# A change to a kernel

A Trainium2 kernel in Tile. Each change is traced through the code before it is run; then its result is given, and at the end why.

## The kernel

This version passes the check below.

~~~python
from contextlib import ExitStack
import concourse.bass as bass
import concourse.tile as tile
from concourse import mybir
from concourse.masks import make_identity
from concourse._compat import with_exitstack
F32 = mybir.dt.float32
AF = mybir.ActivationFunctionType
ALU = mybir.AluOpType
AX = mybir.AxisListType
PSUM = bass.MemoryType.PSUM
DRAM = bass.MemoryType.DRAM
P = 128
DIM = 256
INNER = 384
NST = 8
RANK = 48
KD = DIM // P
KI = INNER // P
KF = 2 * DIM // P
VBUF = 5
EBUF = 7
ROWS = 8
TOK = 512
CK = DIM // 8
EPS = 1e-5
SHARE = 1.2
RATE = 7.2
_VECS = [
    ("norm_g", KD), ("norm_b", KD), ("norm2_g", KD), ("norm2_b", KD), ("fuse_b1", KF),
    ("dt_b_f", KI), ("dt_b_b", KI), ("D_f", KI), ("D_b", KI), ("gate", KI),
    ("A_f", KI * NST), ("A_b", KI * NST), ("dw", KI * 9), ("bh", KD), ("bf", 1), ("bg", 1), ("gamma", 1),
]
_AT, _n = {}, 0
for _k, _w in _VECS:
    _AT[_k] = (_n, _n + _w)
    _n += _w
NVEC = _n
@with_exitstack
def block_then_attention_kernel(
    ctx: ExitStack,
    tc: tile.TileContext,
    x: bass.AP,
    vecs: bass.AP,
    rows: bass.AP,
    w_in: bass.AP,
    w_x: bass.AP,
    w_dt: bass.AP,
    w_pw: bass.AP,
    w_out: bass.AP,
    w1: bass.AP,
    w2: bass.AP,
    w_f: bass.AP,
    w_g: bass.AP,
    w_h: bass.AP,
    w_o: bass.AP,
    out: bass.AP,
):
    nc = tc.nc
    B, H, W, _ = x.shape
    NBLK = H // ROWS
    N = H * W
    const = ctx.enter_context(tc.tile_pool(name="const", bufs=1))
    dram = ctx.enter_context(tc.tile_pool(name="dram", bufs=1, space=DRAM))
    x1d = [dram.tile([P, 4 * DIM], F32, name=f"x1d{i}") for i in range(B * NBLK)]
    fgd = [dram.tile([P, TOK], F32, name=f"fgd{i}") for i in range(B * NBLK)]
    vod = [dram.tile([P, 4 * (DIM + 1)], F32, name=f"vod{i}") for i in range(B * NBLK)]
    ident = const.tile([P, P], F32, name="ident")
    make_identity(nc, ident)
    vec = const.tile([P, NVEC], F32, name="vec")
    nc.sync.dma_start(out=vec, in_=vecs)
    row = const.tile([P, DIM], F32, name="row")
    nc.scalar.dma_start(out=row, in_=rows[:, 0, :])
    def v(name, i=0, n=1):
        a = _AT[name][0] + i
        return vec[:, a : a + n]
    xv = x.rearrange("b (i wr t2) (wc t1) c -> b i t2 wr wc (t1 c)", t2=2, wr=ROWS // 2, t1=2)
    ov = out.rearrange("b (i wr t2) (wc t1) c -> b i t2 wr wc (t1 c)", t2=2, wr=ROWS // 2, t1=2)
    wp = ctx.enter_context(tc.tile_pool(name="w", bufs=1))
    win = wp.tile([P, KD, 2 * INNER], F32, name="win")
    nc.sync.dma_start(out=win, in_=w_in.rearrange("(k p) f -> p k f", p=P))
    wx = wp.tile([P, KI, P], F32, name="wx")
    nc.scalar.dma_start(out=wx, in_=w_x.rearrange("(k p) f -> p k f", p=P))
    wdt = wp.tile([P, INNER], F32, name="wdt")
    nc.scalar.dma_start(out=wdt, in_=w_dt)
    wpw = wp.tile([P, KI, INNER], F32, name="wpw")
    nc.sync.dma_start(out=wpw, in_=w_pw.rearrange("(k p) f -> p k f", p=P))
    wout = wp.tile([P, KI, DIM], F32, name="wout")
    nc.scalar.dma_start(out=wout, in_=w_out.rearrange("(k p) f -> p k f", p=P))
    wf1 = wp.tile([P, KD, 2 * DIM], F32, name="wf1")
    nc.sync.dma_start(out=wf1, in_=w1.rearrange("(k p) f -> p k f", p=P))
    wf2 = wp.tile([P, KF, DIM], F32, name="wf2")
    nc.scalar.dma_start(out=wf2, in_=w2.rearrange("(k p) f -> p k f", p=P))
    wfg = wp.tile([P, KD, P], F32, name="w_fg")
    for h, src in enumerate((w_f, w_g)):
        nc.scalar.dma_start(
            out=wfg[:, :, 64 * h : 64 * h + 64],
            in_=src.rearrange("(k p) f -> p k f", p=P)[:, :, 64 * h : 64 * h + 64],
        )
    one = ctx.enter_context(tc.tile_pool(name="one", bufs=1))
    two = ctx.enter_context(tc.tile_pool(name="two", bufs=2))
    three = ctx.enter_context(tc.tile_pool(name="three", bufs=3))
    st = ctx.enter_context(tc.tile_pool(name="st", bufs=4))
    vp = ctx.enter_context(tc.tile_pool(name="vp", bufs=VBUF))
    ep = ctx.enter_context(tc.tile_pool(name="ep", bufs=EBUF))
    ps = ctx.enter_context(tc.tile_pool(name="ps", bufs=3, space=PSUM))
    pss = ctx.enter_context(tc.tile_pool(name="pss", bufs=1, space=PSUM))
    pso = ctx.enter_context(tc.tile_pool(name="pso", bufs=1, space=PSUM))
    NKC = N // P
    QB = 256
    NQ = N // P
    NI = NKC // 4
    def bank():
        return ps.tile([P, TOK], F32, tag="ps", name="bank")
    def behind(ins, last):
        if last is not None:
            tc.add_manual_dep(
                ins.ins, last.ins.name,
                mybir.DependencyInfo(mybir.DependencyClass.NoSync, mybir.DependencyReason.DATA), reason="side by side",
            )
        return ins
    turn = [0]
    def aside(shape=(P, TOK)):
        i = turn[0]
        turn[0] = (i + 1) % 4
        return pss.tile(list(shape), F32, tag=f"q{i}", name=f"q{i}")
    def four():
        return [
            pss.tile([P, TOK], F32, tag=f"q{i}", name=f"q{i}") for i in ((turn[0] - 1 - r) % 4 for r in range(4))
        ]
    b_in = wp.tile([P, 2 * KI], F32, name="b_in")
    b_f1 = wp.tile([P, KF], F32, name="b_f1")
    for wt, vb, vg, bt, nf in (
        (win, "norm_b", "norm_g", b_in, 2 * KI),
        (wf1, "norm2_b", "norm2_g", b_f1, KF),
    ):
        pb = bank()
        for f in range(nf):
            for k in range(KD):
                nc.tensor.matmul(
                    pb[:, f : f + 1], lhsT=wt[:, k, f * P : (f + 1) * P], rhs=v(vb, k),
                    start=(k == 0), stop=(k == KD - 1),
                )
        if bt is b_in:
            nc.vector.tensor_copy(bt, pb[:, :nf])
        else:
            nc.vector.tensor_tensor(bt, pb[:, :nf], v("fuse_b1", 0, KF), ALU.add)
        for k in range(KD):
            nc.vector.tensor_scalar(wt[:, k, :], wt[:, k, :], v(vg, k), None, ALU.mult)
    a_sc = wp.tile([P, 2, KI * NST], F32, name="a_sc")
    for d, name in enumerate(("A_f", "A_b")):
        nc.scalar.activation(a_sc[:, d, :], v(name, 0, KI * NST), AF.Exp)
    nc.vector.tensor_scalar(a_sc, a_sc, -1.0, None, ALU.mult)
    dsum = wp.tile([P, KI], F32, name="dsum")
    nc.vector.tensor_tensor(dsum, v("D_f", 0, KI), v("D_b", 0, KI), ALU.add)
    alpha = wp.tile([P, KI], F32, name="alpha")
    nc.scalar.activation(alpha, v("gate", 0, KI), AF.Sigmoid)
    half_a = wp.tile([P, KI], F32, name="half_a")
    nc.vector.tensor_scalar(half_a, alpha, 0.5, None, ALU.mult)
    one_a = wp.tile([P, KI], F32, name="one_a")
    nc.vector.tensor_scalar(one_a, alpha, -1.0, 1.0, ALU.mult, ALU.add)
    b_fg = wp.tile([P, 1], F32, name="b_fg")
    nc.vector.tensor_copy(b_fg[:64, :], v("bf")[:64, :])
    nc.vector.tensor_copy(b_fg[64:, :], v("bg")[64:, :])
    mhalf = wp.tile([P, 4], F32, name="mhalf")
    nc.gpsimd.memset(mhalf, -0.5)
    wv = wp.tile([P, KD, DIM], F32, name="wv")
    bv = wp.tile([P, DIM], F32, name="bv")
    wh = one.tile([P, KD, DIM], F32, tag="ff", name="wh")
    nc.sync.dma_start(out=wh, in_=w_h.rearrange("(k p) f -> p k f", p=P))
    wo = one.tile([P, KD, DIM], F32, tag="zs", name="wo")
    nc.scalar.dma_start(out=wo, in_=w_o.rearrange("(k p) f -> p k f", p=P))
    whT = one.tile([P, KD, DIM], F32, tag="yz", name="whT")
    for k in range(KD):
        pw = bank()
        for j in range(KD):
            nc.tensor.transpose(pw[:, j * P : (j + 1) * P], wh[:, j, k * P : (k + 1) * P], ident)
        nc.scalar.copy(whT[:, k, :], pw[:, :DIM])
    for j in range(KD):
        pw = bank()
        for k in range(KD):
            nc.tensor.matmul(
                pw[:, :DIM], lhsT=whT[:, k, j * P : (j + 1) * P], rhs=wo[:, k, :],
                start=(k == 0), stop=(k == KD - 1),
            )
        nc.vector.tensor_scalar(wv[:, j, :], pw[:, :DIM], v("gamma"), None, ALU.mult)
    bhw = one.tile([P, KD, P], F32, tag="y", name="bhw")
    for k in range(KD):
        nc.vector.tensor_copy(bhw[:, k, :], v("bh", k).to_broadcast([P, P]))
    pb = bank()
    for k in range(KD):
        nc.tensor.matmul(
            pb[:, :DIM], lhsT=bhw[:, k, :], rhs=wo[:, k, :], start=(k == 0), stop=(k == KD - 1)
        )
    bo = one.tile([P, DIM], F32, tag="norm", name="bo")
    nc.scalar.dma_start(out=bo, in_=rows[:, 1, :])
    nc.vector.tensor_tensor(bv, pb[:, :DIM], bo, ALU.add)
    nc.vector.tensor_scalar(bv, bv, v("gamma"), None, ALU.mult)
    xp = wp.tile([P, KI, ROWS + 2, W + 2], F32, name="xp")
    nc.gpsimd.memset(xp, 0.0)
    dw = wp.tile([P, 9, P], F32, name="dw")
    wide = [ep.tile([P, 2 * TOK], F32, tag="eq", name="wide") for _ in range(2)]
    diags = [dw[:, j, :] for j in range(9)] + [t[:, a : a + P] for t in wide for a in range(0, 2 * TOK, P)]
    for j in range(9 * (KI - 1)):
        nc.vector.tensor_scalar(diags[j], ident, v("dw", j), None, ALU.mult)
    heads, steps, us, merged, gates, keys = {}, {}, {}, {}, {}, {}
    ready = {"head": -1, "halo": -1, "tail": -1}
    def layernorm(dst, src):
        stats = st.tile([P, 4, 6], F32, tag="stats", name="stats")
        mv = st.tile([P, 4, 2], F32, tag="mv", name="mv")
        for t in range(4):
            nc.vector.bn_stats(stats[:, t, :], src[:, t, :])
        for t in range(4):
            nc.vector.bn_aggr(mv[:, t, :], stats[:, t, :])
        ve = st.tile([P, 4], F32, tag="ve", name="ve")
        rstd = st.tile([P, 4], F32, tag="rstd", name="rstd")
        nc.gpsimd.tensor_scalar(ve, mv[:, :, 1], EPS, None, ALU.add)
        nc.gpsimd.tensor_tensor(rstd, ve, mhalf, ALU.pow)
        for t in range(4):
            nc.vector.tensor_scalar(
                dst[:, t, :], src[:, t, :], mv[:, t, 0:1], rstd[:, t : t + 1], ALU.subtract, ALU.mult
            )
    def to_channels(dst, src):
        for k in range(KD):
            pt = aside()
            for t in range(4):
                nc.tensor.transpose(pt[:, t * P : (t + 1) * P], src[:, t, k * P : (k + 1) * P], ident)
            nc.scalar.copy(dst[:, k, :], pt)
            yield 0.44
    def load_rows(dst, at):
        b, i = divmod(at, NBLK)
        for t2 in range(2):
            for wr in range(ROWS // 2):
                nc.sync.dma_start(
                    out=dst[wr * 32 : (wr + 1) * 32, 2 * t2 : 2 * t2 + 2, :].rearrange("p t c -> p (t c)"),
                    in_=xv[b, i, t2, wr],
                )
    def load_head(at):
        xt = one.tile([P, 4, DIM], F32, tag="norm", name="xt")
        load_rows(xt, at)
        heads[at] = xt
    def head(at):
        xt = heads.pop(at)
        layernorm(xt, xt)
        yield 5.0
        xnT = two.tile([P, KD, TOK], F32, tag="xnT", name="xnT")
        yield from to_channels(xnT, xt)
        xc = three.tile([P, KI, TOK], F32, tag="xc", name="xc")
        for f in range(KI):
            pp = aside()
            for k in range(KD):
                nc.tensor.matmul(
                    pp, lhsT=win[:, k, f * P : (f + 1) * P], rhs=xnT[:, k, :],
                    start=(k == 0), stop=(k == KD - 1),
                )
            nc.scalar.activation(xc[:, f, :], pp, AF.Identity, bias=b_in[:, f : f + 1])
            yield 1.72
        heads[at] = xnT, xc
        ready["head"] = at
    def gate(at, whole):
        xnT = heads[at][0]
        zs = one.tile([P, KI, TOK], F32, tag="zs", name="zs")
        for f in range(KI):
            pz = aside()
            for k in range(KD):
                nc.tensor.matmul(
                    pz, lhsT=win[:, k, INNER + f * P : INNER + (f + 1) * P], rhs=xnT[:, k, :],
                    start=(k == 0), stop=(k == KD - 1),
                )
            nc.scalar.activation(zs[:, f, :], pz, AF.Silu, bias=b_in[:, KI + f : KI + f + 1])
            if not whole:
                yield 1.72
        gates[at] = zs
        if whole:
            yield 5.2
    def prepare(at):
        _, xc = heads[at]
        pj = aside()
        for k in range(KI):
            nc.tensor.matmul(pj, lhsT=wx[:, k, :], rhs=xc[:, k, :], start=(k == 0), stop=(k == KI - 1))
        proj = one.tile([P, TOK], F32, tag="proj", name="proj")
        nc.scalar.copy(proj, pj)
        yield 2.58
        pbc = aside((P, 4, 2, 64))
        for t in range(4):
            nc.tensor.transpose(pbc[:, t].rearrange("p d e -> p (d e)"), proj[:, t * P : (t + 1) * P], ident)
        bc = two.tile([P, 4, 2, 2 * NST], F32, tag="bc", name="bc")
        nc.vector.tensor_copy(bc, pbc[:, :, :, RANK:])
        cbn = st.tile([P, 8, NST], F32, tag="cbn", name="cbn")
        bc8 = bc.rearrange("p t d e -> p (t d) e")
        nc.vector.tensor_tensor(cbn, bc8[:, :, :NST], bc8[:, :, NST:], ALU.mult)
        cb = st.tile([P, 8], F32, tag="cb", name="cb")
        nc.vector.tensor_reduce(cb, cbn, AX.X, ALU.add)
        yield 1.1
        dts = [two.tile([P, KI, TOK], F32, tag="dt", name="dt") for _ in range(2)]
        for f in range(KI):
            pds = [aside() for _ in range(2)]
            with tc.high_priority():
                last = None
                for d in range(2):
                    last = behind(
                        nc.tensor.matmul(
                            pds[d], lhsT=wdt[64 * d : 64 * d + RANK, f * P : (f + 1) * P],
                            rhs=proj[64 * d : 64 * d + RANK, :], start=True, stop=True,
                        ),
                        last,
                    )
            for d in range(2):
                nc.scalar.activation(
                    dts[d][:, f, :], pds[d], AF.Silu, bias=v("dt_b_b" if d else "dt_b_f", f)
                )
            if at >= NBLK:
                yield 1.1
        steps[at] = bc, cb, dts, {}
        if at < NBLK:
            yield 3.3
            if at > 0:
                yield from gate(at - 1, True)
        decays(at, 0, 0)
    def decays(at, n, d):
        _, _, dts, es = steps[at]
        e = three.tile([P, KI, 3 * P], F32, tag="e", name="e")
        lo = P * (1 - d)
        for f in range(KI):
            nc.scalar.activation(
                e[:, f, :], dts[d][:, f, lo : lo + 3 * P], AF.Exp,
                scale=a_sc[:, d, f * NST + n : f * NST + n + 1],
            )
        es[d, n] = e
    def inputs(at, d):
        _, xc = heads[at]
        dts = steps[at][2]
        u = two.tile([P, 4, INNER], F32, tag="u", name="u")
        for f in range(KI):
            uT = two.tile([P, TOK], F32, tag="uT", name="uT")
            nc.vector.tensor_tensor(uT, dts[d][:, f, :], xc[:, f, :], ALU.mult)
            pu = bank()
            for t in range(4):
                nc.tensor.transpose(pu[:, t * P : (t + 1) * P], uT[:, t * P : (t + 1) * P], ident)
            nc.scalar.copy(u[:, :, f * P : (f + 1) * P], pu.rearrange("p (t c) -> p t c", t=4))
            yield 1.04
        us[at, d] = u
    def scan(at, ensue):
        bc, cb, dts, es = steps[at]
        if at == 0:
            yield from inputs(at, 0)
        yield from inputs(at, 1)
        decays(at, 0, 1)
        u = us[at, 0], us[at, 1]
        y = one.tile([P, 4, INNER], F32, tag="y", name="y")
        for t in range(4):
            nc.scalar.activation(y[:, t, :], u[0][:, t, :], AF.Copy, scale=cb[:, 2 * t : 2 * t + 1])
        for t in range(4):
            nc.vector.scalar_tensor_tensor(
                y[:, t, :], u[1][:, t, :], cb[:, 2 * t + 1 : 2 * t + 2], y[:, t, :], ALU.mult, ALU.add
            )
            if t % 2:
                yield 1.1
        order = ((0, 1, 2, 3), (3, 2, 1, 0))
        hs = {}
        def place(d, j):
            if at < NBLK and (2 * j + d) % 4 == 3:
                return pso.tile([P, TOK], F32, tag="pso", name="pa")
            return bank()
        def turned(d, j):
            n, k = divmod(j, 3)
            off = (order[d][k + 1] - (1 - d)) * P
            pa = place(d, j)
            for f in range(KI):
                nc.tensor.transpose(pa[:, f * P : (f + 1) * P], es[d, n][:, f, off : off + P], ident)
            return pa
        def decayed(d, j, pa):
            n, k = divmod(j, 3)
            t0 = order[d][k]
            p = three.tile([P, INNER], F32, tag="p", name="p")
            if k == 0:
                nc.vector.scalar_tensor_tensor(
                    p, pa[:, :INNER], bc[:, t0, d, n : n + 1], u[d][:, t0, :], ALU.mult, ALU.mult
                )
            else:
                nc.vector.tensor_tensor(p, pa[:, :INNER], hs[d], ALU.mult)
            return p
        def given(d, j, p):
            n, k = divmod(j, 3)
            t = order[d][k + 1]
            nc.vector.scalar_tensor_tensor(
                y[:, t, :], p, bc[:, t, d, NST + n : NST + n + 1], y[:, t, :], ALU.mult, ALU.add
            )
        def carried(d, j, p):
            n, k = divmod(j, 3)
            if k < 2:
                t = order[d][k + 1]
                hs[d] = three.tile([P, INNER], F32, tag="h", name="h")
                nc.vector.scalar_tensor_tensor(
                    hs[d], u[d][:, t, :], bc[:, t, d, n : n + 1], p, ALU.mult, ALU.add
                )
        early = True
        pas = {}
        if early:
            pas[0, 0] = turned(0, 0)
        for j in range(3 * NST + 1):
            n, k = divmod(j, 3)
            first, second = j < 3 * NST, j > 0
            if early and k == 2 and n + 1 < NST:
                decays(at, n + 1, 1)
            if not early and first and k == 0 and n > 0:
                decays(at, n, 1)
            if first and k == 1 and n + 1 < NST:
                decays(at, n + 1, 0)
            if not early:
                if first:
                    pas[0, j] = turned(0, j)
                if second:
                    pas[1, j - 1] = turned(1, j - 1)
            p0 = decayed(0, j, pas.pop((0, j))) if first else None
            p1 = decayed(1, j - 1, pas.pop((1, j - 1))) if second else None
            if first:
                given(0, j, p0)
                if early:
                    if j + 1 < 3 * NST:
                        pas[0, j + 1] = turned(0, j + 1)
                    pas[1, j] = turned(1, j)
                yield 1.3
                carried(0, j, p0)
            if second:
                carried(1, j - 1, p1)
                given(1, j - 1, p1)
            yield 2.0
            if j == 3 * NST - 4:
                ensue = ensue()
            if j >= 3 * NST - 4:
                for cost in ensue:
                    yield cost
                    if j < 3 * NST and cost > 2.0:
                        break
        merged[at] = y
    def halo(at):
        i = at % NBLK
        xc = heads[at][1]
        if i == 0:
            nc.gpsimd.memset(xp[:, :, 0, :], 0.0)
        else:
            nc.scalar.copy(xp[:, :, 0, :], xp[:, :, ROWS, :])
        for f in range(KI):
            for t2 in range(2):
                nc.scalar.copy(
                    xp[:, f, 1 : ROWS + 1, 1 : W + 1].rearrange(
                        "p (wr t2) (wc t1) -> p t2 t1 wr wc", t2=2, t1=2
                    )[:, t2],
                    xc[:, f, t2 * 256 : (t2 + 1) * 256].rearrange("p (t1 wr wc) -> p t1 wr wc", t1=2, wr=ROWS // 2),
                )
        if i == NBLK - 1:
            nc.gpsimd.memset(xp[:, :, ROWS + 1, :], 0.0)
        else:
            xn = heads[at + 1][1]
            for t1 in range(2):
                nc.scalar.copy(
                    xp[:, :, ROWS + 1, 1 : W + 1].rearrange("p f (wc t1) -> p f t1 wc", t1=2)[:, :, t1],
                    xn[:, :, t1 * P : t1 * P + W // 2],
                )
    def merge(at):
        y = merged.pop(at)
        xc = heads[at][1]
        for f in range(KI):
            py = bank()
            for t in range(4):
                nc.tensor.transpose(py[:, t * P : (t + 1) * P], y[:, t, f * P : (f + 1) * P], ident)
            nc.vector.scalar_tensor_tensor(xc[:, f, :], xc[:, f, :], dsum[:, f : f + 1], py, ALU.mult, ALU.add)
            yield 1.1
        for f in range(KI):
            nc.scalar.activation(xc[:, f, :], xc[:, f, :], AF.Copy, scale=half_a[:, f : f + 1])
    def depthwise(ydw, dense, taps):
        for f in range(KI):
            if f < dense:
                pc = aside()
                for tap in range(taps):
                    dy, dx = divmod(tap, 3)
                    nc.tensor.matmul(
                        pc, lhsT=diags[9 * f + tap], rhs=xp[:, f, dy : dy + ROWS, dx : dx + W],
                        start=(tap == 0), stop=(tap == taps - 1),
                    )
                    if tap % 3 == 2:
                        yield 2.6
                if taps == 9:
                    nc.scalar.copy(ydw[:, f, :], pc)
                    continue
            o = ydw[:, f, :].rearrange("p (r c) -> p r c", r=ROWS)
            for tap in range(taps if f < dense else 0, 9):
                dy, dx = divmod(tap, 3)
                x_tap = xp[:, f, dy : dy + ROWS, dx : dx + W]
                w_tap = v("dw", 9 * f + tap)
                if tap == 0:
                    nc.vector.tensor_scalar(o, x_tap, w_tap, None, ALU.mult)
                elif f < dense and tap == taps:
                    nc.vector.scalar_tensor_tensor(
                        o, x_tap, w_tap, pc.rearrange("p (r c) -> p r c", r=ROWS), ALU.mult, ALU.add
                    )
                else:
                    nc.vector.scalar_tensor_tensor(o, x_tap, w_tap, o, ALU.mult, ALU.add)
                if tap % 3 == 2:
                    yield 2.0
    ydws = {}
    def conv(at):
        b = at // NBLK
        ydw = one.tile([P, KI, TOK], F32, tag="ff", name="ydw")
        ydws[at] = ydw
        yield from depthwise(ydw, KI - 1 if b == 0 else 1, 9 if b == 0 else 7)
    def next_head(at):
        if at + 1 < LAST:
            yield from head(at + 1)
        halo(at)
        ready["halo"] = at
        yield 0.0
    def tail(at):
        b, i = divmod(at, NBLK)
        zs, s, ydw = gates.pop(at), heads.pop(at)[1], ydws.pop(at)
        xo = one.tile([P, 4, DIM], F32, tag="xo", name="xo")
        load_rows(xo, at)
        yz = one.tile([P, KI, TOK], F32, tag="yz", name="yz")
        for f in range(KI):
            pw = aside()
            for k in range(KI):
                nc.tensor.matmul(
                    pw, lhsT=wpw[:, k, f * P : (f + 1) * P], rhs=ydw[:, k, :],
                    start=(k == 0), stop=(k == KI - 1),
                )
            for t2 in range(2):
                nc.scalar.activation(
                    yz[:, f, t2 * 256 : (t2 + 1) * 256].rearrange("p (t1 wr wc) -> p t1 wr wc", t1=2, wr=ROWS // 2),
                    pw.rearrange("p (wr t2 wc t1) -> p t2 t1 wr wc", wr=ROWS // 2, t2=2, t1=2)[:, t2],
                    AF.Gelu,
                )
            yield 2.58
        for f in range(KI):
            nc.vector.scalar_tensor_tensor(
                yz[:, f, :], yz[:, f, :], one_a[:, f : f + 1], s[:, f, :], ALU.mult, ALU.add
            )
            nc.vector.tensor_tensor(yz[:, f, :], yz[:, f, :], zs[:, f, :], ALU.mult)
            yield 1.3
        for t2 in range(2):
            po = aside((P, 2, DIM))
            for t1 in range(2):
                t = 2 * t2 + t1
                for k in range(KI):
                    nc.tensor.matmul(
                        po[:, t1, :], lhsT=yz[:, k, t * P : (t + 1) * P], rhs=wout[:, k, :],
                        start=(k == 0), stop=(k == KI - 1),
                    )
            nc.vector.tensor_tensor(xo[:, 2 * t2 : 2 * t2 + 2, :], po, xo[:, 2 * t2 : 2 * t2 + 2, :], ALU.add)
            yield 3.2
        h2 = one.tile([P, 4, DIM], F32, tag="norm", name="h2")
        layernorm(h2, xo)
        yield 5.0
        for t in range(4):
            nc.gpsimd.tensor_tensor(xo[:, t, :], xo[:, t, :], row, ALU.add)
        h2T = one.tile([P, KD, TOK], F32, tag="yz", name="h2T")
        yield from to_channels(h2T, h2)
        if at + 3 < LAST:
            load_head(at + 3)
        ff = one.tile([P, KF, TOK], F32, tag="ff", name="ff")
        for f in range(KF):
            pf = aside()
            for k in range(KD):
                nc.tensor.matmul(
                    pf, lhsT=wf1[:, k, f * P : (f + 1) * P], rhs=h2T[:, k, :],
                    start=(k == 0), stop=(k == KD - 1),
                )
            nc.scalar.activation(ff[:, f, :], pf, AF.Gelu, bias=b_f1[:, f : f + 1])
            yield 1.72
        for t2 in range(2):
            pq = aside((P, 2, DIM))
            for t1 in range(2):
                t = 2 * t2 + t1
                for k in range(KF):
                    nc.tensor.matmul(
                        pq[:, t1, :], lhsT=ff[:, k, t * P : (t + 1) * P], rhs=wf2[:, k, :],
                        start=(k == 0), stop=(k == KF - 1),
                    )
            nc.vector.tensor_tensor(xo[:, 2 * t2 : 2 * t2 + 2, :], pq, xo[:, 2 * t2 : 2 * t2 + 2, :], ALU.add)
            yield 4.0
        nc.sync.dma_start(out=x1d[at], in_=xo.rearrange("p t c -> p (t c)"))
        yield 0.0
        xT = one.tile([P, KD, TOK], F32, tag="ff", name="xT")
        yield from to_channels(xT, xo)
        pf = aside()
        for k in range(KD):
            nc.tensor.matmul(pf, lhsT=wfg[:, k, :], rhs=xT[:, k, :], start=(k == 0), stop=(k == KD - 1))
        fg = two.tile([P, TOK], F32, tag="uT", name="fg")
        nc.scalar.activation(fg, pf, AF.Identity, bias=b_fg)
        nc.sync.dma_start(out=fgd[at], in_=fg)
        yield 1.72
        vst = one.tile([P, 4, DIM + 1], F32, tag="yz", name="vst")
        nc.gpsimd.memset(vst[:, :, DIM : DIM + 1], 1.0)
        for t in range(4):
            po = aside()
            for k in range(KD):
                nc.tensor.matmul(
                    po[:, :DIM], lhsT=xT[:, k, t * P : (t + 1) * P], rhs=wv[:, k, :],
                    start=(k == 0), stop=(k == KD - 1),
                )
            nc.vector.tensor_tensor(vst[:, t, :DIM], po[:, :DIM], bv, ALU.add)
            yield 1.2
        nc.sync.dma_start(out=vod[at], in_=vst.rearrange("p t c -> p (t c)"))
    LAST = B * NBLK
    def side(at):
        if at == 0:
            yield from next_head(0)
            load_head(2)
            return
        if at >= NBLK:
            yield from weave(conv(at - 1), 24.0, gate(at - 1, False), 5.2)
        else:
            yield from conv(at - 1)
        yield from weave(tail(at - 1), 46.0, next_head(at), 14.0)
        ready["tail"] = at - 1
    def weave(a, na, b, nb):
        da, db, ga, gb = 0.0, 0.0, True, True
        while ga or gb:
            if ga and (not gb or da * nb <= db * na):
                c = next(a, None)
                if c is None:
                    ga = False
                    continue
                da += c
            else:
                c = next(b, None)
                if c is None:
                    gb = False
                    continue
                db += c
            yield c
    def first_layer():
        beside = []
        def more():
            while beside:
                cost = next(beside[0], None)
                if cost is not None:
                    return cost
                beside.pop(0)
            return None
        def drain(what, at):
            while ready[what] < at:
                cost = more()
                if cost is None:
                    break
                yield cost
        load_head(0)
        yield from head(0)
        load_head(1)
        yield from prepare(0)
        for at in range(LAST):
            beside.append(side(at))
            def ensue():
                if at + 1 < LAST:
                    yield from drain("head", at + 1)
                    yield from prepare(at + 1)
            credit = 0.0
            for cost in scan(at, ensue):
                yield cost
                credit += SHARE * cost
                while credit > 0.0:
                    cost = more()
                    if cost is None:
                        break
                    credit -= cost
                    yield cost
            yield from drain("halo", at)
            if at + 1 < LAST:
                yield from inputs(at + 1, 0)
            yield from merge(at)
        yield from drain("tail", LAST - 2)
        yield from conv(LAST - 1)
        yield from gate(LAST - 1, False)
        yield from tail(LAST - 1)
        ready["tail"] = LAST - 1
    layer = first_layer()
    gqs, vts, quarters = {}, {}, {}
    def quarter(b, pool, tag):
        fQ = pool.tile([P, N // 4], F32, tag=tag, name="fQ")
        for i in range(NBLK):
            nc.sync.dma_start(
                out=fQ[CK * (i % 4) : CK * (i % 4 + 1), (i // 4) * TOK : (i // 4 + 1) * TOK],
                in_=fgd[b * NBLK + i][:CK, :],
            )
        quarters[b] = fQ
    def load_queries(b, q):
        gq = two.tile([P, P], F32, tag="gq", name="gq")
        i, t = divmod(q, 4)
        for r in range(4):
            nc.sync.dma_start(
                out=gq[CK * r : CK * (r + 1), :], in_=fgd[b * NBLK + i][64 : 64 + CK, t * P : (t + 1) * P]
            )
        gqs[b, q] = gq
    def load_values(b, q, n):
        vt = vp.tile([P, 2, DIM + 1], F32, tag="vt", name="vt")
        a = 2 * (n % 2) * (DIM + 1)
        nc.sync.dma_start(
            out=vt.rearrange("p t c -> p (t c)"), in_=vod[b * NBLK + n // 2][:, a : a + 2 * (DIM + 1)]
        )
        vts[b, q, n] = vt
    def weights(b, q, es):
        fQ, gq = quarters[b], gqs.pop((b, q))
        mx = one.tile([P, TOK], F32, tag="mx", name="mx")
        for g in range(2):
            pr = four()
            with tc.high_priority():
                last = None
                for s in range(4):
                    at = g * TOK + s * P
                    for r in range(4):
                        ins = nc.tensor.matmul(
                            pr[r][:, s * P : (s + 1) * P], lhsT=fQ[CK * r : CK * (r + 1), at : at + P],
                            rhs=gq[CK * r : CK * (r + 1), :], start=True, stop=True,
                        )
                        last = behind(ins, last)
            for a in range(2):
                e = ep.tile([P, 2, TOK], F32, tag="eq", name="eq")
                for j in range(2):
                    nc.scalar.copy(e[:, j, :], pr[2 * a + j])
                es.append(e)
            yield
            for r in range(4):
                e = es[2 * g + r // 2]
                if g == 0 and r == 0:
                    nc.vector.tensor_tensor(mx, e[:, 0, :], e[:, 1, :], ALU.max)
                elif g == 1 or r > 1:
                    nc.vector.tensor_tensor(mx, mx, e[:, r % 2, :], ALU.max)
            if g == 0:
                yield
        nc.vector.tensor_tensor(mx[:, :QB], mx[:, :QB], mx[:, QB:], ALU.max)
        yield
        pm = aside()
        for c in range(2):
            nc.tensor.transpose(pm[:, c * P : (c + 1) * P], mx[:, c * P : (c + 1) * P], ident)
        nm = st.tile([P, 1], F32, tag="nm", name="nm")
        nc.vector.tensor_reduce(nm, pm[:, :QB], AX.X, ALU.max, negate=True)
        nmb = two.tile([P, P], F32, tag="nb", name="nmb")
        nc.vector.tensor_copy(nmb, nm.to_broadcast([P, P]))
        pn = aside()
        nc.tensor.transpose(pn[:, :P], nmb, ident)
        nb = two.tile([P, P], F32, tag="nb", name="nb")
        nc.scalar.copy(nb, pn[:, :P])
        yield
        for n, e in enumerate(es):
            e8 = e.rearrange("p r (s q) -> p (r s) q", s=4)
            nc.vector.tensor_tensor(e8, e8, nb.unsqueeze(1).broadcast_to([P, 8, P]), ALU.add)
            nc.scalar.activation(e, e, AF.Exp)
            yield
    debt = [0.0]
    def fill(us):
        debt[0] += us
        while debt[0] > 0:
            cost = next(layer, None)
            if cost is None:
                debt[0] = 0.0
                break
            debt[0] -= cost
    def until(at):
        while ready["tail"] < at and next(layer, None) is not None:
            pass
    SLOTS = (
        (three, "xc"), (three, "e"), (two, "u"), (two, "dt"), (one, "y"), (one, "yz"), (three, "xc"), (three, "e"),
        (three, "xc"), (three, "e"), (two, "u"), (two, "dt"), (two, "xnT"), (two, "xnT"), (one, "ff"), (one, "zs"),
    )
    def load_late_queries(b, q):
        gq = three.tile([P, QB], F32, tag="h", name="gq")
        for r in range(4):
            nc.sync.dma_start(
                out=gq[CK * r : CK * (r + 1), :],
                in_=fgd[b * NBLK + q // 2][64 : 64 + CK, (q % 2) * QB : (q % 2 + 1) * QB],
            )
        gqs[b, q] = gq
    def load_late_values(b, q, n):
        g, r = divmod(n, 4)
        vt = vp.tile([P, 2, DIM + 1], F32, tag="vt", name="vt")
        a = 2 * (g % 2) * (DIM + 1)
        nc.sync.dma_start(
            out=vt.rearrange("p t c -> p (t c)"),
            in_=vod[b * NBLK + 4 * (g // 2) + r][:, a : a + 2 * (DIM + 1)],
        )
        vts[b, q, n] = vt
    def late_weights(b, q, odd, es):
        if b not in quarters:
            quarter(b, one, "norm" if b % 2 else "xo")
        fQ, gq = quarters[b], gqs.pop((b, q))
        mx = two.tile([P, 2, QB], F32, tag="uT", name="mx")
        for g in range(4):
            pr = four()
            for s in range(2):
                at = (g // 2) * TOK + (2 * (g % 2) + s) * P
                for r in range(4):
                    nc.tensor.matmul(
                        pr[r][:, s * QB : (s + 1) * QB], lhsT=fQ[CK * r : CK * (r + 1), at : at + P],
                        rhs=gq[CK * r : CK * (r + 1), :], start=True, stop=True,
                    )
            for a in range(2):
                pool, tag = SLOTS[8 * odd + 2 * g + a]
                e = pool.tile([P, 2, 2, QB], F32, tag=tag, name="eT")
                for j in range(2):
                    nc.scalar.copy(e[:, j], pr[2 * a + j].rearrange("p (s q) -> p s q", s=2))
                if g == 0 and a == 0:
                    nc.vector.tensor_tensor(mx, e[:, 0], e[:, 1], ALU.max)
                else:
                    for j in range(2):
                        nc.vector.tensor_tensor(mx, mx, e[:, j], ALU.max)
                es.append(e)
                yield
        yield
        yield
        both = one.tile([P, 2, QB], F32, tag="mx", name="m2")
        m2, nb = both[:, 0, :], both[:, 1, :]
        nc.vector.tensor_tensor(m2, mx[:, 0, :], mx[:, 1, :], ALU.max)
        pm = aside()
        for c in range(2):
            nc.tensor.transpose(pm[:, c * P : (c + 1) * P], m2[:, c * P : (c + 1) * P], ident)
        nm = st.tile([P, 2], F32, tag="nm", name="nm")
        nc.vector.tensor_reduce(
            nm, pm[:, :QB].rearrange("p (c k) -> p c k", c=2), AX.X, ALU.max, negate=True
        )
        wide = three.tile([P, 2, P], F32, tag="p", name="nmb")
        for c in range(2):
            nc.vector.tensor_copy(wide[:, c, :], nm[:, c : c + 1].to_broadcast([P, P]))
        yield
        pn = aside()
        for c in range(2):
            nc.tensor.transpose(pn[:, c * P : (c + 1) * P], wide[:, c, :], ident)
        nc.scalar.copy(nb, pn[:, :QB])
        for n, e in enumerate(es):
            e4 = e.rearrange("p r s q -> p (r s) q")
            nc.vector.tensor_tensor(e4, e4, nb.unsqueeze(1).broadcast_to([P, 4, QB]), ALU.add)
            nc.scalar.activation(e, e, AF.Exp)
            if n % 2:
                yield
    def outcome(b, q, res, sums):
        i, t = divmod(q, 4)
        for c, acc in enumerate(sums):
            rg = st.tile([P, 1], F32, tag="rg", name="rg")
            nc.vector.reciprocal(rg, acc[:, DIM : DIM + 1])
            nc.vector.scalar_tensor_tensor(res[:, c, :], acc[:, :DIM], rg, res[:, c, :], ALU.mult, ALU.add)
        a = (t % 2) * DIM
        for wr in range(ROWS // 2):
            nc.sync.dma_start(
                out=ov[b, i, t // 2, wr][:, a : a + len(sums) * DIM],
                in_=res[wr * 32 : (wr + 1) * 32].rearrange("p t c -> p (t c)"),
            )
    def load_rest(b, q, pool, tag, n):
        i, t = divmod(q, 4)
        res = pool.tile([P, n, DIM], F32, tag=tag, name="res")
        nc.sync.dma_start(
            out=res.rearrange("p t c -> p (t c)"), in_=x1d[b * NBLK + i][:, t * DIM : (t + n) * DIM]
        )
        return res
    def attend_late(b, q, odd, es, beside, after):
        res = load_rest(b, 2 * q, one, "proj", 2)
        first = bank() if odd else pso.tile([P, TOK], F32, tag="pso", name="acc")
        sums = [first, bank()]
        for n in range(16):
            if n + 4 < 16:
                load_late_values(b, q, n + 4)
            elif after:
                load_late_values(*after, n + 4 - 16)
            g, r = divmod(n, 4)
            e, vt = es[2 * g + r // 2], vts.pop((b, q, n))
            for s in range(2):
                for c in range(2):
                    nc.tensor.matmul(
                        sums[c][:, : DIM + 1], lhsT=e[:, r % 2, s, c * P : (c + 1) * P], rhs=vt[:, s, :],
                        start=(n == 0 and s == 0), stop=(n == 15 and s == 1),
                    )
            if beside:
                next(beside, None)
        outcome(b, 2 * q, res, sums)
    def attend(b, q, es, own, beside, following):
        res = load_rest(b, q, two, "res", 1)
        acc = pso.tile([P, TOK], F32, tag="pso", name="acc")
        for k in range(NI):
            for h in range(2):
                n = 2 * k + h
                if n + 4 < 2 * NI:
                    load_values(b, q, n + 4)
                else:
                    following(n + 4 - 2 * NI)
                vt = vts.pop((b, q, n))
                for s in range(2):
                    a = (2 * h + s) * P
                    nc.tensor.matmul(
                        acc[:, : DIM + 1], lhsT=es[k // 2][:, k % 2, a : a + P], rhs=vt[:, s, :],
                        start=(n == 0 and s == 0), stop=(n == 2 * NI - 1 and s == 1),
                    )
            next(own, None)
            next(beside, None)
            fill(RATE)
        outcome(b, q, res, [acc])
    def ensuing(b, q):
        a = b * (NQ // 2) + q + 1
        return divmod(a, NQ // 2) if a < B * NQ // 2 else None
    def twice(pieces):
        while True:
            for _ in range(2):
                if next(pieces, 0) == 0:
                    return
            yield
    until(NBLK - 1)
    quarter(0, one, "fQ")
    load_queries(0, 0)
    for n in range(4):
        load_values(0, 0, n)
    es = []
    own = weights(0, 0, es)
    for _ in own:
        fill(RATE)
    a = 0
    while True:
        b, q = divmod(a, NQ)
        b1, q1 = divmod(a + 1, NQ)
        if q1 == 0:
            until((b1 + 1) * NBLK - 1)
        ahead = []
        late = ready["tail"] == LAST - 1 and q1 % 2 == 0
        if late:
            n0 = (b1, q1 // 2)
            load_late_queries(*n0)
            beside = twice(late_weights(*n0, 0, ahead))
            attend(b, q, es, own, beside, lambda n: load_late_values(*n0, n))
            es = ahead
            break
        if q1 == 0:
            quarter(b1, one, "fQ")
        load_queries(b1, q1)
        beside = weights(b1, q1, ahead)
        attend(b, q, es, own, beside, lambda n: load_values(b1, q1, n))
        es, own = ahead, beside
        a += 1
    odd, block = 0, n0
    while block:
        after = ensuing(*block)
        beside, ahead = None, []
        if after:
            load_late_queries(*after)
            beside = late_weights(*after, 1 - odd, ahead)
        attend_late(*block, odd, es, beside, after)
        odd, block, es = 1 - odd, after, ahead
def _chunks(a, n):
    import numpy as np
    a = np.asarray(a)
    return a.reshape(n, P, -1).transpose(1, 0, 2).reshape(P, -1)
def _layout(i):
    import numpy as np
    L0 = {k[8:]: np.asarray(v) for k, v in i.items() if k.startswith("L0_conv_")}
    L1 = {k[8:]: np.asarray(v) for k, v in i.items() if k.startswith("L1_conv_")}
    def twice(bias, extra):
        t = np.zeros((P, 1), np.float32)
        for r in (0, 64):
            t[r : r + CK, 0] = bias
            t[r + CK, 0] = extra
        return t
    def wide(w):
        t = np.zeros((DIM, P), np.float32)
        t[:, 0:CK] = w
        t[:, 64 : 64 + CK] = w
        return t
    cols = {
        "norm_g": _chunks(L0["norm_g"], KD),
        "norm_b": _chunks(L0["norm_b"], KD),
        "norm2_g": _chunks(L0["norm2_g"], KD),
        "norm2_b": _chunks(L0["norm2_b"], KD),
        "fuse_b1": _chunks(L0["fuse_b1"], KF),
        "dt_b_f": _chunks(L0["fwd_dt_b"], KI),
        "dt_b_b": _chunks(L0["bwd_dt_b"], KI),
        "D_f": _chunks(L0["fwd_D"], KI),
        "D_b": _chunks(L0["bwd_D"], KI),
        "gate": _chunks(L0["gate"], KI),
        "A_f": _chunks(L0["fwd_A_log"], KI),
        "A_b": _chunks(L0["bwd_A_log"], KI),
        "dw": _chunks(L0["dw_kernel"].reshape(9, INNER).T, KI),
        "bh": _chunks(L1["bh"], KD),
        "bf": twice(L1["bf"], 1.0),
        "bg": twice(L1["bg"], 0.0),
        "gamma": np.broadcast_to(L1["gamma"].reshape(1, 1), (P, 1)),
    }
    w_dt = np.zeros((P, INNER), np.float32)
    w_dt[0:RANK] = L0["fwd_dt_W"]
    w_dt[64 : 64 + RANK] = L0["bwd_dt_W"]
    return {
        "x": np.asarray(i["x"]),
        "vecs": np.concatenate([cols[k] for k, _ in _VECS], axis=1),
        "rows": np.broadcast_to(np.stack([L0["fuse_b2"], L1["bo"]])[None], (P, 2, DIM)),
        "w_in": L0["in_proj_W"],
        "w_x": np.concatenate([L0["fwd_xproj_W"], L0["bwd_xproj_W"]], axis=1),
        "w_dt": w_dt,
        "w_pw": L0["pw_W"],
        "w_out": L0["out_W"],
        "w1": L0["fuse_W1"],
        "w2": L0["fuse_W2"],
        "w_f": wide(L1["Wf"]),
        "w_g": wide(L1["Wg"]),
        "w_h": L1["Wh"],
        "w_o": L1["Wo"],
    }
def kernel(**inputs):
    import numpy as _np
    import concourse.bacc as _bacc
    import concourse.tile as _tile
    from concourse import mybir as _mybir
    from concourse.bass_utils import run_bass_kernel_spmd as _run
    nc = _bacc.Bacc("TRN2", target_bir_lowering=False, num_devices=1)
    arrays, args = {}, []
    for name, a in _layout(inputs).items():
        a = _np.ascontiguousarray(a)
        arrays[f"in_{name}_dram"] = a
        args.append(
            nc.dram_tensor(f"in_{name}_dram", a.shape, _mybir.dt.from_np(a.dtype), kind="ExternalInput").ap()
        )
    shape = inputs["x"].shape
    args.append(nc.dram_tensor("out_0_dram", shape, _mybir.dt.float32, kind="ExternalOutput").ap())
    with _tile.TileContext(nc) as tc:
        block_then_attention_kernel(tc, *args)
    r = _run(nc, [arrays], core_ids=[0])
    return r.results[0]["out_0_dram"]
~~~

## The check

Each version is built for the chip and then run in the instruction-level simulator with its race detector on. The run must end, and the outputs must be finite and agree with the reference within bounds. A version can fail by a data race, a semaphore race, a deadlock, NaN or inf, wrong values, a read of memory that it has not written, or a refusal by the build. The simulator fills memory that was never written with NaN and refuses most reads of bytes that still belong to an earlier tile. Tile gives a tile its slot at its first write; tiles of one tag take their slots in the order in which the code first writes them, while other ready work may be reordered; a deadlock over slots is found when the kernel is built.

## Change 1, to the kernel above

~~~diff
--- before.py
+++ after.py
@@ -19,7 +19,7 @@
 KI = INNER // P
 KF = 2 * DIM // P
 VBUF = 5
-EBUF = 7
+EBUF = 6
 ROWS = 8
 TOK = 512
 CK = DIM // 8
@@ -372,7 +372,7 @@
         def decayed(d, j, pa):
             n, k = divmod(j, 3)
             t0 = order[d][k]
-            p = three.tile([P, INNER], F32, tag="p", name="p")
+            p = three.tile([P, INNER], F32, tag="p", name="p", bufs=2)
             if k == 0:
                 nc.vector.scalar_tensor_tensor(
                     p, pa[:, :INNER], bc[:, t0, d, n : n + 1], u[d][:, t0, :], ALU.mult, ALU.mult
@@ -502,7 +502,7 @@
     ydws = {}
     def conv(at):
         b = at // NBLK
-        ydw = one.tile([P, KI, TOK], F32, tag="ff", name="ydw")
+        ydw = one.tile([P, KI, TOK], F32, tag="ydw", name="ydw")
         ydws[at] = ydw
         yield from depthwise(ydw, KI - 1 if b == 0 else 1, 9 if b == 0 else 7)
     def next_head(at):
@@ -601,18 +601,27 @@
             nc.vector.tensor_tensor(vst[:, t, :DIM], po[:, :DIM], bv, ALU.add)
             yield 1.2
         nc.sync.dma_start(out=vod[at], in_=vst.rearrange("p t c -> p (t c)"))
+        ready["tail"] = at
     LAST = B * NBLK
     def side(at):
         if at == 0:
             yield from next_head(0)
             load_head(2)
             return
-        if at >= NBLK:
-            yield from weave(conv(at - 1), 24.0, gate(at - 1, False), 5.2)
+        if at <= NBLK:
+            if at == NBLK:
+                yield from weave(conv(at - 1), 24.0, gate(at - 1, False), 5.2)
+            else:
+                yield from conv(at - 1)
+            yield from weave(tail(at - 1), 46.0, next_head(at), 14.0)
+        elif at == NBLK + 1:
+            yield from onward(at)
         else:
-            yield from conv(at - 1)
-        yield from weave(tail(at - 1), 46.0, next_head(at), 14.0)
-        ready["tail"] = at - 1
+            yield from weave(tail(at - 2), 46.0, onward(at), 43.0)
+    def onward(at):
+        yield from conv(at - 1)
+        yield from gate(at - 1, False)
+        yield from next_head(at)
     def weave(a, na, b, nb):
         da, db, ga, gb = 0.0, 0.0, True, True
         while ga or gb:
@@ -672,7 +681,6 @@
         yield from conv(LAST - 1)
         yield from gate(LAST - 1, False)
         yield from tail(LAST - 1)
-        ready["tail"] = LAST - 1
     layer = first_layer()
     gqs, vts, quarters = {}, {}, {}
     def quarter(b, pool, tag):
@@ -817,7 +825,7 @@
         nc.vector.tensor_reduce(
             nm, pm[:, :QB].rearrange("p (c k) -> p c k", c=2), AX.X, ALU.max, negate=True
         )
-        wide = three.tile([P, 2, P], F32, tag="p", name="nmb")
+        wide = three.tile([P, 2, P], F32, tag="p", name="nmb", bufs=2)
         for c in range(2):
             nc.vector.tensor_copy(wide[:, c, :], nm[:, c : c + 1].to_broadcast([P, P]))
         yield
~~~

### Trace

1. The hunks in order.
   - `EBUF` 7 to 6: pool `ep`, tag `eq`, 4096 B per slot.
   - `p` gets `bufs=2`: pool `three`, tag `p`, 1536 B per slot.
   - `ydw` moves from tag `ff` to a new tag `ydw` in pool `one`, 6144 B.
   - `tail` now ends with `ready["tail"] = at`.
   - `side` is split at `NBLK` and `NBLK + 1`. The new `onward` runs conv, gate and next_head. From `NBLK + 2` on, `tail(at - 2)` runs beside `onward(at)`.
   - The closing `ready["tail"] = LAST - 1` is removed.
   - `nmb`, also tag `p`, gets `bufs=2`.

2. Sizes. `wr * 32` rows of `wc` give W = 64. `fQ` holds `N // 4` columns, filled with `(i // 4) * TOK`, which fits N = 4096 and NBLK = 8. The shape of x is not printed. The branches on `at >= NBLK`, and `b1` with its own quarter, make sense only for B of at least 2; the trace takes B = 2, which gives LAST = 16.

3. Space, in bytes per partition with 32 B padding.
   - const: 512 + 448 + 1024 = 1984.
   - w: about 42176.
   - one: 8192 (`ff`) + 6144 each for `zs`, `yz`, `y`, `ydw` + 4096 each for `norm`, `xo`, `fQ` + 2048 each for `proj`, `mx` = 49152.
   - two: 2 × 20992 = 41984.
   - three: 3 × (6144 + 4608 + 1536) + 2 × 1536 = 39936.
   - st: 2176. vp: 5 × 2080 = 10400. ep: 6 × 4096 = 24576.
   - Total 212384, against the roughly 208 KiB (212992) that the Trainium skill's SBUF page gives as usable. Only a few hundred B are left, so it fits narrowly.

4. Tag `p` with two slots. In one trip of `scan`, `p0` and `p1` are both made, then `given` and `carried` read both before the next trip makes another. At most two are live. `nmb` is alone there and passes the same count. Closed by `p1 = decayed(1, j - 1, ...)` standing before the `carried` and `given` calls that consume both.

5. Tag `eq` with six slots. `attend` holds four `es` tiles and `weights` makes four more. Trip k=0 makes two, a total of six. Trip k=2 makes two more: one takes `es[0]`, last read at k=1, and the other needs `es[1]`, last read at k=3. Does the k=3 matmul depend on the blocked copy? It reads `es[1]`, whose Exp was emitted in the previous `attend`: `weights` yields nine times, eight of them are consumed there, and only the fourth Exp remains for `next(own, None)` at k=0. The accumulator is in `pso` and the values come by DMA. So the k=3 matmul needs nothing from that copy; the copy is only delayed, and no cycle shows. The two `wide` tiles are last read by the b=0 convolutions, which precede `tail(NBLK - 1)` and hence the end of `until(NBLK - 1)`.

6. `side` by hand for NBLK = 8.
   - at=8: conv(7) and gate(7), then tail(7) beside next_head(8).
   - at=9: `onward(9)`: conv(8), gate(8), next_head(9); no tail.
   - at=10: tail(8) beside conv(9), gate(9), next_head(10).
   - at=15: tail(13) beside conv(14), gate(14), next_head(15).

7. Is `heads[at + 1]` loaded in time? tail(7) calls `load_head(10)`, which head(10) consumes in side 9. In side 10, tail(8) calls `load_head(11)` and head(11) pops it in the same weave. The pop comes after conv (5.2 + 2.0 + 12.0 = 19.2) and gate (5.16), at 24.36. The weave picks the second stream there only once the tail is past 24.36 × 46 / 43 = 26.06. The tail calls `load_head` after 7.74 + 3.9 + 6.4 + 5.0 + 0.88 = 23.92, on the advance that brings it to 25.64. So the entry exists; closed by that arithmetic.

8. Single-slot tiles across the same weave.
   - `ydw`: the new one is first written after 5.2 of conv, when the tail is past 5.56, thus at 7.74, with all three `pw` groups already emitted.
   - `zs`: the new one is written after 19.2, while the old one's last read is emitted by 11.64.
   - `xc`, three slots: xc(at-2) is last read by 11.64, and xc(at+1) is written beyond 24.36 + 5.88. In side 9 only xc(8), xc(9) and xc(10) are live.
   - `xp`: conv(at-1) precedes halo(at) within `onward`.
   The order holds in each case.

9. The last trips. After the loop `first_layer` runs `yield from drain("tail", LAST - 2)`, then `conv(LAST - 1)`, `gate(LAST - 1, False)`, `tail(LAST - 1)`. Side 15 ends with tail(13), so `ready["tail"]` reaches 13. Which call produces tail(14)? The drain asks `while ready[what] < at` with at = 14; `more()` empties `beside`, returns None, and `if cost is None: break` leaves quietly. Next come conv(15), gate(15) and tail(15). No printed call gives `tail(LAST - 2)`: `side` would reach it only at `at == LAST`, and `range(LAST)` stops before that. The hunk at the end of `first_layer` only deletes a line, and the hunk offsets (+9 before it, +8 after it) leave no room for another addition.

10. What goes unwritten. `tail` alone writes `x1d[at]`, `fgd[at]` and `vod[at]`, so `x1d[14]`, `fgd[14]` and `vod[14]` get no write. Does a wait guard their readers? tail(15) sets `ready["tail"] = 15`, so `until((b1 + 1) * NBLK - 1)` is met. `late` can also become true, since it tests only `LAST - 1`.

11. The readers. For b=1, `quarter` loops `for i in range(NBLK)` and reads `fgd[b * NBLK + i][:CK, :]`, which includes i=6, index 14. `load_late_queries`, or `load_queries` on the other path, reads `fgd[14]`. `load_late_values` reads `vod[b * NBLK + 4 * (g // 2) + r]` with g // 2 = 1 and r = 2, again 14. `load_rest` reads `x1d[14]`. Nothing skips the block, and these addresses do not depend on data.

12. Weighing. Space, slots and weave order close. The missing tail for block LAST - 2 is certain on every schedule when B is at least 2, and it is met at the first read of the last image's keys, before any arithmetic could carry NaN to the output. The forecast is a read of DRAM tiles that were never written; a complaint at build time about a tile without a writer would be the same fault seen earlier.

Verdict before the run: it reads memory that it has not written, or goes out of bounds (chance of passing: 3 in 100).

### Result

The version deadlocked.

~~~text
DeadlockException: Deadlock detected!
Tile xo_10295 (needed by I-10296, InstDMACopy from kernel.py::234) is waiting for a slot of tag 'xo' (without tag= or offset=, a tile's tag is its name) of pool 'one' (bufs=1); all of that tag's slots are held by xo_8961.
Tile gq_9878 (needed by I-9879, InstDMACopy from kernel.py::698) is waiting for a slot of tag 'gq' (without tag= or offset=, a tile's tag is its name) of pool 'two' (bufs=2); all of that tag's slots are held by gq_9064, gq_9446.
Tile ydw_9003 (needed by I-9168, InstTensorScalarPtr from kernel.py::493) is waiting for a slot of tag 'ydw' (without tag= or offset=, a tile's tag is its name) of pool 'one' (bufs=1); all of that tag's slots are held by ydw_7977.
Tile q2_9084 (needed by I-9088, InstMatmult from kernel.py::719) is waiting for a slot of tag 'q2' (without tag= or offset=, a tile's tag is its name) of pool 'pss' (bufs=1); all of that tag's slots are held by q2_9004.
Tile vt_9458 (needed by I-9459, InstDMACopy from kernel.py::705) is waiting for a slot of tag 'vt' (without tag= or offset=, a tile's tag is its name) of pool 'vp' (bufs=5); all of that tag's slots are held by vt_9355, vt_9359, vt_9404, vt_9408, vt_9454.
Tile res_10365 (needed by I-10366, InstDMACopy from kernel.py::857) is waiting for a slot of tag 'res' (without tag= or offset=, a tile's tag is its name) of pool 'two' (bufs=2); all of that tag's slots are held by res_9451, res_9883.
If the tiles on a line above must be live at the same time, raise bufs= for their tag or give some of them another tag.
  line 1024, in kernel: with _tile.TileContext(nc) as tc:
~~~

## Trying a fix

The new `weave(tail(at - 2), ..., onward(at), ...)` set it off. `tail` reads the old `ydw_7977` in three `pw` groups, but the weave starts `conv` after one. Its `pc`, `q2_9004`, is then freed only by the line 493 write (I-9168), which needs the slot of `ydw_7977`. Meanwhile `four()` brings `q2_9084`, waiting for `q2_9004`; its matmuls are chained by `behind`. As its second tile is q2, `turn` was 0: the last `pw` group comes later, on q0, behind that blocked chain. Only after it is `ydw_7977` freed: a cycle. The xo, gq, vt and res lines follow. All `pw` groups must precede `pc`; a second `ydw` slot lacks space. Step 9's missing `tail(LAST - 2)` needs mending too.

~~~diff
--- before.py
+++ after.py
@@ -618,5 +618,8 @@
             yield from onward(at)
         else:
-            yield from weave(tail(at - 2), 46.0, onward(at), 43.0)
+            behindhand = tail(at - 2)
+            for _ in range(KI):
+                yield next(behindhand)
+            yield from weave(behindhand, 38.0, onward(at), 43.0)
     def onward(at):
         yield from conv(at - 1)
@@ -678,5 +681,6 @@
                 yield from inputs(at + 1, 0)
             yield from merge(at)
-        yield from drain("tail", LAST - 2)
+        yield from drain("tail", LAST - 3)
+        yield from tail(LAST - 2)
         yield from conv(LAST - 1)
         yield from gate(LAST - 1, False)
~~~

Three tail pieces now emit every reader of the old `ydw` before `pc` takes its bank, so its write waits only for earlier work. At 24.36 of `onward`, the tail has passed 29, beyond `load_head` at 25.64. `tail(LAST - 2)` fills the blocks for index `LAST - 2` before `conv(LAST - 1)` reuses `ydw`. No space is added. The main risk is tag `eq`: six slots still make one copy wait for the k=3 matmuls, which seem independent of it. Chance of passing: 80 in 100.

The patched version passed the check.

The patched version passed; it was not run on a chip. The patch cures both faults. It gives up the overlap of three tail pieces with `onward`, and `tail(LAST - 2)` is woven with no other generator of `first_layer`; that hunk was not tested by itself. "freed only by the line 493 write (I-9168)" is false: by the hunk numbers line 493 is the `tap == 0` write, at f=1, and `pc` is read by the `scalar_tensor_tensor` with `tap == taps`, at f=0. That instruction writes the same `ydw_9003` and needs the same slot, so the cycle stands.

## Why change 1 failed

The deciding rule, from the stated check, is that tiles of one tag are first written in code order: a `pw` emitted after `four()` cannot take its bank before it. In the original, each `conv` followed the previous `tail` completely, so the slot that `ydw` takes never depended on later code. The patched version restores that for the three groups that read the old `ydw`.

On a chip. The build stops while the instructions are being ordered, so no program exists and nothing reaches a chip.

The trace in hindsight. Step 8 went wrong in its conclusion, "The order holds in each case". It placed the first vector write of `ydw` correctly but never asked what `conv` already held. `pc = aside()` takes its bank at `conv`'s first advance, with the tail at 2.58. The step also treated the weave as uninterrupted, although `fill(RATE)` stops it and `four()` claims every `q` tag. Step 12's "slots and weave order close" fails with it. Following `turn` through `aside()` and `four()` would have shown the cycle.

The omission in steps 9 to 11 is real in the printed code: no call makes `tail(LAST - 2)`. The build stopped earlier, so its unwritten read was not run. The patched version lacks this fault: it drains to `LAST - 3`, reached by the last side's `tail(LAST - 3)`, then calls `tail(LAST - 2)`.

To carry over. When a change interleaves two generators that draw PSUM tiles from single-slot rotating tags, list what each holds at every yield. Check that no held tile waits for a slot whose release needs one of those tags after another user, here `four()`, has claimed them and itself waits for the held tile.
